# Stacked graph attention layers with layer norms over nodes and edges

A Trainium2 kernel in raw Bass, and a series of changes to it. Each change is traced through the code, then its result is given.

The kernel pads 25000 edges to `NG` = 49 groups of 512 and runs a chain of graph attention phases, with one hand-written instruction stream per engine. GpSimd gathers and scatters table rows through the index rows of `idx`, the sync engine moves dense rows, TensorE transposes and multiplies into eight PSUM banks, and VectorE and ScalarE do the scans, softmaxes and norms. Inside a phase, `groups`, `pipeline` and `at_tiles` walk the groups over ring buffers of four slots and double buffers, and `count`, `slot_done` and `Chain` wait on semaphores whose thresholds follow the group number. Between phases every engine drains, adds 1 to `phase` and waits for five arrivals per barrier, except that GpSimd's first arrival is a bare `arrive`.

## The inputs

The reference program's inputs, by name, type and shape:

~~~text
x: float32 [50000, 128]
src: int32 [25000]
dst: int32 [25000]
edge_attr_64: float32 [25000, 64]
L0_gnn_W1: float32 [128, 64]
L0_gnn_al1: float32 [4, 16]
L0_gnn_ar1: float32 [4, 16]
L0_gnn_b1: float32 [64]
L0_gnn_W2: float32 [64, 128]
L0_gnn_al2: float32 [1, 128]
L0_gnn_ar2: float32 [1, 128]
L0_gnn_b2: float32 [128]
L1_gnn_W: float32 [128, 128]
L1_gnn_b: float32 [128]
L2_gnn_W1: float32 [192, 128]
L2_gnn_b1: float32 [128]
L2_gnn_W2: float32 [128, 128]
L2_gnn_b2: float32 [128]
L2_gnn_Wm: float32 [128, 128]
L2_gnn_bm: float32 [128]
L2_gnn_Wx: float32 [128, 128]
L2_gnn_bx: float32 [128]
L2_gnn_Ws: float32 [128, 128]
L2_gnn_bs: float32 [128]
L3_gnn_W: float32 [128, 128]
L3_gnn_att: float32 [1, 256]
L3_gnn_bias: float32 [128]
~~~

## The kernel

This version passes the check below. Parts that the changes do not touch are left out, as marked.

~~~python
from contextlib import ExitStack
import concourse.bass as bass
from concourse import mybir
F32 = mybir.dt.float32
BF16 = mybir.dt.bfloat16
I32 = mybir.dt.int32
U32 = mybir.dt.uint32
U8 = mybir.dt.uint8
ALU = mybir.AluOpType
ACT = mybir.ActivationFunctionType
X = mybir.AxisListType.X
P = 128
N, E, F = 50000, 25000, 128
HEADS, HID = 4, 16
HF = HEADS * HID
FW = HF + HEADS
PW = FW + HEADS
HW = HF + 1
EF = 64
GT = 4
GE = GT * P
NG = -(-E // GE)
NT = NG * GT
CH = 2 * P
NQ = NT * P // CH
EP = NT * P
RING = 4
BODIES = NG // RING
NJ = N // P
NTAIL = N - NJ * P
DK = 8
DH = DK // 2
DP = 4
DC = NG * DK
DTAIL = NJ - (2 * NG - 1) * DH
DLAST = NJ - (NG - 1) * DK
SKIP = 1 << 16
BIG = 1.0e38
FAR = -3.0e38
EPS = 1e-5
SLOPE = 0.2
assert NG % RING == 1 and NQ * 2 == NT and 0 < DLAST < DK and DK * F == 2 * GE
def program(nc, x, src, dst, ea, W1, al1, ar1, b1, W2, al2, ar2, b2, L1W, L1b,
            M1, m1, M2, m2, Mm, bm, Mx, bx, Ms, bs, W3, att, b4, out):
    def dram(name, shape, dt=F32):
        return nc.dram_tensor(name, shape, dt, kind="Internal").ap()
# ... lines 47 to 55 left out
    with ExitStack() as ctx:
        def sb(name, shape, dt=F32):
            return ctx.enter_context(nc.sbuf_tensor(name, shape, dt))
        def sem(name):
            return ctx.enter_context(nc.semaphore(name))
        bank = [ctx.enter_context(nc.psum_tensor(f"bank{n}", [P, 512], F32)) for n in range(8)]
# ... lines 62 to 84 left out
        BB = sb("BB", [P, 16])
# ... lines 86 to 113 left out
        SRC, DST, LAST, FIRST = range(4)
# ... lines 115 to 118 left out
        def part(start, n):
            return big[:, start * GE:start * GE + n]
# ... lines 121 to 126 left out
        MX = part(2, 2 * GE).rearrange("p (s e) -> p s e", s=2)
# ... lines 128 to 131 left out
        xload = sb("xload", [P, 2, GT, F])
        xloadf = xload[:, :, :, :].rearrange("p r t f -> p r (t f)")
        ring = sb("ring", [P, RING, 2, GT, F])
        ringf = ring[:, :, :, :, :].rearrange("p r a t f -> p r a (t f)")
        outr = sb("outr", [P, RING, GT, F])
        outf = outr[:, :, :, :].rearrange("p r t f -> p r (t f)")
        xT = sb("xT", [P, 2, 2, GE])
        xlast = sb("xlast", [P, DK, F])
        msg = sb("msg", [P, 2, GT, F])
        G = sb("G", [P, 2, GE])
        z = sb("z", [P, 2, GT, F])
        hT = sb("hT", [P, 2, 3, GE])
        blocks = [t.rearrange("p n -> p n") for t in (
            msg[:, :, :, :].rearrange("p s t f -> p (s t f)"), G[:, :, :].rearrange("p s e -> p (s e)"),
            z[:, :, :, :].rearrange("p s t f -> p (s t f)"), xload[:, :, :, :].rearrange("p s t f -> p (s t f)"),
            outf[:, 0:2, :].rearrange("p s e -> p (s e)"), outf[:, 2:4, :].rearrange("p s e -> p (s e)"),
            big[:, NT * FW:NT * FW + 2 * GE],
            xT[:, 0, :, :].rearrange("p n e -> p (n e)"), xT[:, 1, :, :].rearrange("p n e -> p (n e)"),
            hT[:, 0, 0:2, :].rearrange("p n e -> p (n e)"), hT[:, 1, 0:2, :].rearrange("p n e -> p (n e)"))]
        wide = [blocks[n].rearrange("p (h c) -> p h c", h=HEADS) for n in (0, 1, 2, 9, 4, 5, 6)]
        kf = [t.rearrange("p (k f) -> p k f", f=F) for t in blocks]
        y = (kf[0:2], kf[2:4])
        y4 = [xT[:, n // 2, n % 2, :].rearrange("p (k f) -> p k f", f=F) for n in range(RING)]
        s23 = kf[7]
        xin = (kf[6], kf[9], kf[10], xlast[:])
        dxT = blocks[0][:, 0:DP * F]
        waste = (kf[1], kf[2])
        stat = blocks[3][:, 0:2 * DC].rearrange("p (c n) -> p c n", n=2)
        cross = sb("cross", [P, DC, 4])
        temps = [blocks[n][:, h * GE:h * GE + DC] for n in (7, 8) for h in range(2)]
        rates = cv[:, :, :].rearrange("p n c -> p (n c)")[:, 0:4 * DC].rearrange("p (n c) -> p n c", n=4)
        rate4 = cross[:, :, 0]
        rate = sb("rate", [P, RING, 4, DK])
        sd = sb("sd", [P, DK])
        epsc = sb("epsc", [P, 1])
        stats = sb("stats", [P, DK, 6])
        mv = sb("mv", [P, 2, DK, 2])
        rn = sb("rn", [P, 2, GT, 2])
        dots = sb("dots", [P, GT, 2])
        dotv = sb("dotv", [P, 2, DK - DP, 4])
        logit = sb("logit", [P, NT, 1])
        alpha = sb("alpha", [P, NT, HEADS])
        own = sb("own", [P, NT])
        carry = sb("carry", [P, 4, HEADS])
        R1 = G
        idle = sem("idle")
        phase = sem("phase")
        sems = {}
        def sem_of(name):
            if name not in sems:
                sems[name] = sem(name)
            return sems[name]
        def S(name):
            return sem_of(shared(name)[0])
        SHARED = {
            "in": (4, {"a": 2 * GT * 16, "c": GT * 16, "e": GT * 16, "g": GT * 16}),
            "out": (4, {"a": 16, "d": 16, "e": 16, "f": 16, "g": 16}),
            "sc": (4, {"b": GT * 16, "d": GT * 16, "f": GT * 16, "h": GT * 16}),
            "ld": (2, {"d": 16, "e": 16, "g": 16, "h": 16}),
            "tr": (1, {"a": 1, "b": 1, "d": 1, "e": 1, "f": 1, "h": 1}),
            "scan": (1, {"b": 1, "d": 1, "e": 1, "h": 1}),
            "mm": (1, {"a": 1, "b": 1, "d": 1, "e": 1, "h": 1}),
            "z": (1, {"d": 1, "e": 1, "f": 1, "h": 1}),
            "din": (4, {"n": 32, "m": 32}),
            "var": (1, {"d": 1, "e": 1, "f": 1, "h": 1}),
            "sd": (1, {"d": 1, "e": 1, "f": 1, "h": 1}),
            "bn": (1, {"d": 1, "e": 1, "f": 1, "h": 1}),
            "rc": (1, {"d": 1, "e": 1, "f": 1, "h": 1}),
            "st": (1, {"d": 1, "e": 1, "f": 1, "h": 1}),
            "row": (1, {"b": 1, "d": 1, "e": 1, "f": 1, "h": 1}),
            "msg": (1, {"b": 1, "d": 1, "f": 1, "h": 1}),
        }
        def shared(name):
            tag, _, kind = name.partition("_")
            slot = kind[-1] if kind[-1:].isdigit() else ""
            kind = kind[:-1] if slot else kind
            ways, users = SHARED.get(kind, (0, {}))
            if tag not in users or bool(slot) != (ways > 1):
                return name, 0
            uses = len(range(int(slot), NG, ways)) if slot else NG
            start = 0
            for t, per in users.items():
                if t == tag:
                    return "g_" + kind + slot, start
                start += per * uses
        def wait(eng, name, n):
            sem_name, start = shared(name)
            eng.wait_ge(sem_of(sem_name), n + start)
            if eng is nc.sync and not isinstance(n, int):
                pause(eng)
        def pause(eng):
            eng.sem_inc(idle, 1)
        phases = {}
        def arrive(eng):
            phases[eng] = phases.get(eng, 0) + 1
            eng.drain().then_inc(phase, 1)
        def barrier(eng):
            arrive(eng)
            eng.wait_ge(phase, 5 * phases[eng])
        def groups(eng, step):
            for j in range(RING):
                step(0, j)
            with eng.Fori(1, BODIES) as i:
                for j in range(RING):
                    step(i, j)
            step(BODIES, 0)
        def pipeline(eng, stages, between=()):
            least, most = min(lag for lag, _ in stages), max(lag for lag, _ in stages)
            def fixed(g):
                for lag, stage in stages:
                    if 0 <= g - lag < NG:
                        stage((g - lag) // RING, (g - lag) % RING)
            for g in range(least, RING):
                fixed(g)
            parts = max(len(between), 1)
            for n in range(parts):
                with eng.Fori(1 + (BODIES - 1) * n // parts, 1 + (BODIES - 1) * (n + 1) // parts) as i:
                    for j in range(RING):
                        for lag, stage in stages:
                            stage(i + (j - lag) // RING, (j - lag) % RING)
                if between:
                    between[n]()
            for g in range(NG - 1, NG + most):
                fixed(g)
        def count(eng, name, i, j, lag=0, per=1):
            n = RING * i + j + 1 - lag
            if isinstance(n, int) and n <= 0:
                return
            wait(eng, name, n * per)
        def slot_done(eng, name, i, j, per, lag=0):
            n = i + 1 - lag
            if isinstance(n, int) and n <= 0:
                return
            wait(eng, f"{name}{j}", n * per)
        class Chain:
            def __init__(self, eng, name):
                self.eng, self.sem, self.n, self.base, self.per = eng, S(name), 0, 0, None
            def at(self, i, j):
                if self.per is None and not (i == 0 and j == 0 and isinstance(i, int)):
                    self.per = self.n
                if self.per is not None:
                    assert self.n == self.per, (self.n, self.per)
                    self.base = (RING * i + j) * self.per
                self.n = 0
            def do(self, ins):
                ins.then_inc(self.sem, 1)
                self.n += 1
                return ins
            def hold(self):
                self.eng.wait_ge(self.sem, self.base + self.n)
            def link(self, ins):
                self.do(ins)
                self.hold()
        def four(g):
            return bass.ds(g * GT, GT)
        def col(v):
            return v.rearrange("(p a) -> p a", a=1)
        def rowof(v):
            return v.rearrange("(a n) -> a n", a=1)
        FULL = E // CH
        REST = E - FULL * CH
        def prep_sync(sp):
            w = S("weights")
            loads = [
                (W1x[:, 0:HF], W1), (W2_s[0:HF, :], W2), (W2_s[HF:HF + 1, :], rowof(b2)), (raw[:], L1W),
                (M1a[:], M1[0:F, :]), (M1b[:], M1[F:F + EF, :]), (M2_s[:], M2), (Mm_s[:], Mm), (Mx_s[:], Mx),
                (Ms_s[:], Ms), (W3_s[:], W3),
                (bias[:, 0, :], b2.partition_broadcast(P)), (bias[:, 1, :], L1b.partition_broadcast(P)),
                (bias[:, 2, :], bm.partition_broadcast(P)), (bias[:, 3, :], b4.partition_broadcast(P)),
# ... lines 301 to 322 left out
            for to, frm in loads:
                sp.dma_start(to, frm).then_inc(w, 16)
            prep_sync.loads = len(loads)
            sp.wait_ge(S("cont_made"), 2)
            sp.dma_start(cont_d[0, :].rearrange("(q c) -> q c", c=CH), contb[0:NQ, 0, :]).then_inc(S("cont_out"), 16)
# ... lines 328 to 331 left out
        def prep_pool(pool):
            made = S("shapes")
            nc.gpsimd.memset(ident[:], 0.0).then_inc(made, 1)
            nc.gpsimd.memset(before[:], 1.0).then_inc(made, 1)
            nc.gpsimd.memset(after[:], 1.0).then_inc(made, 1)
            pool.wait_ge(made, 3)
            nc.gpsimd.affine_select(out=ident[:], in_=ident[:], compare_op=ALU.not_equal, fill=1.0, base=0,
                                    pattern=[[-1, P]], channel_multiplier=1).then_inc(made, 1)
            nc.gpsimd.affine_select(out=before[:], in_=before[:], compare_op=ALU.is_gt, fill=0.0, base=0,
                                    pattern=[[1, NQ]], channel_multiplier=-1).then_inc(made, 1)
            nc.gpsimd.affine_select(out=after[:], in_=after[:], compare_op=ALU.is_gt, fill=0.0, base=0,
                                    pattern=[[-1, NQ]], channel_multiplier=1).then_inc(made, 1)
        def prep_tensor(pe):
            pe.wait_ge(S("shapes"), 6)
            pe.wait_ge(S("ends"), 1)
            nc.tensor.transpose(bank[5][0:NQ, 0:NQ], cv[0:NQ, 1, 0:1].to_broadcast([NQ, NQ]), ident[0:NQ, 0:NQ])
            nc.tensor.transpose(bank[5][0:NQ, P:P + NQ], cv[0:NQ, 1, CH - 1:CH].to_broadcast([NQ, NQ]),
# ... lines 349 to 354 left out
            for m in range(6):
                if m % 2 == 0 and m:
                    pe.wait_ge(S("torow"), m)
                for r in range(2):
                    ins = nc.tensor.transpose(bank[m % 2][:, r * P:r * P + NQ],
                                              rowsrc[m][0:NQ, r * P:(r + 1) * P], ident[0:NQ, 0:NQ])
                ins.then_inc(S("rowps"), 1)
            pe.wait_ge(S("torow"), 6)
            pe.wait_ge(S("weights"), 16 * LOADS)
            nc.tensor.transpose(bank[0][:, 0:P], raw[:], ident[:])
# ... lines 365 to 382 left out
        def prep_vector(v):
# ... lines 384 to 394 left out
            q = slice(0, NQ)
            v.sem_inc(S("ends"), 1)
            c.do(v.tensor_tensor(first[:], cv[:, 1, :], cv[:, 8, :], ALU.not_equal))
            c.do(v.tensor_tensor(last[:], cv[:, 1, :], cv[:, 9, :], ALU.not_equal))
# ... lines 399 to 422 left out
            c.hold()
            v.sem_inc(S("links"), 1)
            v.wait_ge(S("degc"), 1)
            c.link(v.tensor_copy(carry[q, 0, 0:2], bank[6][q, 0:2]))
# ... lines 427 to 431 left out
            for n, m in ((3, last), (4, first)):
                c.link(v.scalar_tensor_tensor(cv[:, n, :], cv[:, 1, :], -float(SKIP), m[:], ALU.add, ALU.mult))
                c.link(v.tensor_scalar(cv[:, n, :], cv[:, n, :], float(SKIP), None, ALU.add))
            v.sem_inc(S("tomake"), 1)
            for m in range(6):
                v.wait_ge(S("rowps"), m + 1)
                to = idx[:, m, GT:GT + NT] if m < 4 else (lastR if m == 4 else invR)[:, :]
                to = to.rearrange("p (q r) -> p r q", r=2)
                v.tensor_copy(to, bank[m % 2][:, 0:2 * P].rearrange("p (r q) -> p r q", r=2)[:, :, 0:NQ]) \
                    .then_inc(S("torow"), 1)
            v.wait_ge(S("torow"), 6)
            v.memset(ones[:], 1.0)
            v.memset(epsc[:], EPS)
# ... lines 445 to 459 left out
            c.hold()
            v.sem_inc(S("biasc"), 1)
            v.wait_ge(S("wt"), 1)
            c.do(v.tensor_copy(L1T[:], bank[0][:, 0:P]))
# ... lines 464 to 466 left out
            c.hold()
            v.sem_inc(S("attb"), 1)
            v.wait_ge(S("bt"), 1)
            c.link(v.tensor_scalar(bT[:], bank[1][:, :].rearrange("p (n m) -> p n m", n=4)[:, :, 0], 1.0 / F, None,
# ... lines 471 to 473 left out
            c.hold()
            v.sem_inc(S("bcols"), 1)
            v.wait_ge(S("m3"), 1)
            c.do(v.tensor_copy(m3c[:], bank[7][:, 0:1]))
# ... lines 478 to 481 left out
            v.tensor_scalar(b1c[:, 1:2], b1c[:, 0:1], 0.0, None, ALU.min).then_inc(S("b1min"), 1)
            c.do(v.tensor_scalar(b1c[:, 2:3], b1c[:, 0:1], 0.0, None, ALU.max))
            v.wait_ge(S("b1exp"), 1)
            c.hold()
# ... lines 486 to 491 left out
        def prep_scalar(a):
            a.wait_ge(S("b1min"), 1)
            nc.scalar.activation(b1c[:, 3:4], b1c[:, 1:2], ACT.Exp).then_inc(S("b1exp"), 1)
        LOADS = 26
        def at_tiles(step):
            for g in range(NG):
                step(g // RING, g % RING)
        def gather(pool, to, table, kind, g, done):
            for c in range(GT):
# ... lines 501 to 508 left out
        def norm_stats(v, tag):
            def stage(i, j):
                s = j % 2
                count(v, tag + "_z", i, j)
                for k in range(GT):
                    ins = v.bn_stats(stats[:, k, :], z[:, s, k, :])
                ins.then_inc(S(tag + "_bn"), 1)
            return stage
        def norm_var(v, tag):
            def stage(i, j):
                count(v, tag + "_bn", i, j)
                pause(v)
                for k in range(GT):
                    ins = v.bn_aggr(mv[:, 0, k, :], stats[:, k, :])
                ins.then_inc(S(tag + "_var"), 1)
            return stage
        def norm_rate(v, tag):
            def stage(i, j):
                count(v, tag + "_sd", i, j)
                count(v, tag + "_row", i, j, 2)
                v.reciprocal(rn[:, j % 2, :, 0], sd[:, 0:GT]).then_inc(S(tag + "_rc"), 1)
            return stage
        def norm_shift(v, tag, masked=False):
            def stage(i, j):
                s = j % 2
                count(v, tag + "_rc", i, j)
                v.scalar_tensor_tensor(rn[:, s, :, 1], mv[:, 0, 0:GT, 0], -1.0, rn[:, s, :, 0], ALU.mult, ALU.mult) \
                    .then_inc(S("e_rm" if masked else tag + "_st"), 1)
            return stage
        def norm_mask(v):
            def stage(i, j):
                s = j % 2
                count(v, "e_rm", i, j)
                v.tensor_tensor(rn[:, s], rn[:, s], lastR[:, four(RING * i + j)].unsqueeze(2).to_broadcast([P, GT, 2]),
                                ALU.mult).then_inc(S("e_st"), 1)
            return stage
        def norm_sqrt(a, tag, i, j):
            count(a, tag + "_var", i, j)
            nc.scalar.activation(sd[:, 0:GT], mv[:, 0, 0:GT, 1], ACT.Sqrt, bias=epsc[:]).then_inc(S(tag + "_sd"), 1)
# ... lines 548 to 552 left out
        Q = slice(0, NQ)
# ... lines 554 to 589 left out
        def softmax_vector(v, turn, nh, work, spread, guard, to):
            c = Chain(v, f"sm{turn}_dve")
            lg, fm, bm_, ee, fs, bs_, tot = (work[n] for n in range(7))
            def flat(t):
                return t[Q].rearrange("p h c -> p (h c)")
# ... lines 595 to 600 left out
            def back(ap):
                return ap[:, ::-1]
            if spread is not None:
# ... lines 604 to 610 left out
                c.link(v.tensor_tensor_scan(o, d0, d1, 0.0, ALU.mult, ALU.add))
                v.sem_inc(S("sm_ownscan"), 1)
                v.wait_ge(S("sm_owncarry"), turn)
                c.link(v.tensor_copy(carry[Q, 3, 0:1], bank[3][Q, 0:1]))
# ... lines 615 to 624 left out
            c.hold()
            c.link(v.scalar_tensor_tensor(flat(lg), flat(lg), SLOPE, flat(lg), ALU.mult, ALU.max))
            scans(fm, penf, lg, -BIG, ALU.add, ALU.max, False)
            scans(bm_, penb, lg, -BIG, ALU.add, ALU.max, True)
            c.hold()
            v.sem_inc(S("sm_max"), 1)
            v.wait_ge(S("sm_maxrow"), turn + 1)
            for n, pen, b in ((0, linkbp, 4), (1, linkfp, 5)):
# ... lines 633 to 636 left out
            for n in range(2):
                c.do(v.tensor_reduce(carry[Q, n, 0:nh], tot[Q, :, n * P:n * P + NQ], X, ALU.max))
            c.link(v.tensor_tensor(flat(fm), flat(fm), flat(bm_), ALU.max))
            for n, edge in ((0, headp), (1, tailp)):
                for h in range(nh):
                    c.do(v.scalar_tensor_tensor(fm[Q, h, :], edge[Q, :], carry[Q, n, h:h + 1], fm[Q, h, :],
                                                ALU.add, ALU.max))
                c.hold()
            c.link(v.tensor_tensor(flat(lg), flat(lg), flat(fm), ALU.subtract))
            v.sem_inc(S("sm_centred"), 1)
            v.wait_ge(S("sm_exp"), turn + 1)
            scans(fs, keepf, ee, 0.0, ALU.mult, ALU.add, False)
            scans(bs_, keepb, ee, 0.0, ALU.mult, ALU.add, True)
            c.hold()
            v.sem_inc(S("sm_sum"), 1)
            c.link(v.tensor_tensor(flat(tot), flat(fs), flat(ee), ALU.subtract))
            c.link(v.tensor_tensor(flat(tot), flat(tot), flat(bs_), ALU.add))
# ... lines 654 to 664 left out
            c.link(v.tensor_tensor(flat(ee), flat(ee), flat(fs), ALU.mult))
            v.sem_inc(S("sm_alpha"), 1)
            v.wait_ge(S("sm_back"), turn + 1)
            for r in range(2):
# ... lines 669 to 671 left out
        def softmax_scalar(a, turn, nh, work):
            a.wait_ge(S("sm_centred"), turn + 1)
            nc.scalar.activation(work[3][Q].rearrange("p h c -> p (h c)"), work[0][Q].rearrange("p h c -> p (h c)"),
                                 ACT.Exp).then_inc(S("sm_exp"), 1)
# ... lines 676 to 678 left out
        def is_last(i):
            return isinstance(i, int) and i == BODIES
        def dense_load(sp, tag, i, j):
            if not is_last(i):
# ... lines 683 to 686 left out
        def stat_load(sp):
            def stage(i, j):
                count(sp, "n_dotv", i, j, RING)
                count(sp, "n_dtr", i, j, RING)
                dense_load(sp, "n", i, j)
            return stage
        def stat_turn(i, j):
            wait(nc.tensor, f"n_din{j}", 32 * (i + 1))
# ... lines 695 to 706 left out
        def stat_columns(i, j):
            count(nc.scalar, "n_dtr", i, j)
            count(nc.scalar, "n_dmm", i, j, 1)
            nc.scalar.activation(dxT, bank[0][:, 0:DP * F], ACT.Copy).then_inc(S("n_dxT"), 1)
        def statistics(v):
            def stage(i, j):
                s = j % 2
                cols = bass.ds((RING * i + j) * DK, DK)
                wait(v, f"n_din{j}", 32 * (i + 1))
                count(v, "n_moments", i, j, 1)
                for k in range(DK):
                    ins = v.bn_stats(stats[:, k, :], xin[j][:, k, :])
                ins.then_inc(S("n_seen"), 1)
                count(v, "n_cross", i, j, 2)
                for k in range(DP, DK):
                    for n in range(4):
                        at = (k - DP) * 4 + n
                        ins = v.tensor_tensor_reduce(waste[at // DK][:, at % DK, :], xin[j][:, k, :], biasc[:, n, :],
                                                     1.0 / F, 0.0, ALU.mult, ALU.add, dotv[:, s, k - DP, n:n + 1])
                ins.then_inc(S("n_dotv"), 1)
                count(v, "n_dmm", i, j)
                pause(v)
                v.tensor_copy(cross[:, bass.ds((RING * i + j) * DK, DP), :],
                              bank[4 + s][:, 0:4 * DP].rearrange("p (k n) -> p k n", n=4)).then_inc(S("n_dots"), 1)
                count(v, "n_dotv", i, j)
                pause(v)
                v.tensor_copy(cross[:, bass.ds((RING * i + j) * DK + DP, DK - DP), :], dotv[:, s]) \
                    .then_inc(S("n_cross"), 1)
                count(v, "n_seen", i, j)
                count(v, "n_stat", i, j, 2)
                pause(v)
                for k in range(DK):
                    ins = v.bn_aggr(mv[:, s, k, :], stats[:, k, :])
                ins.then_inc(S("n_moments"), 1)
                count(v, "n_moments", i, j)
                pause(v)
                v.tensor_copy(stat[:, cols, :], mv[:, s]).then_inc(S("n_stat"), 1)
            return stage
        def rates_vector(v):
            c = Chain(v, "rates_dve")
            var, w, r, root = temps
            def layer(n):
                def step():
                    c.hold()
                    c.link(v.scalar_tensor_tensor(var, cross[:, :, n], 2.0, w if n else stat[:, :, 1],
                                                  ALU.mult, ALU.add))
                    v.tensor_scalar(var, var, BB[:, 5 * n:5 * n + 1], None, ALU.add).then_inc(S("rates_var"), 1)
                    v.wait_ge(S("rates_root"), n + 1)
                    here = (rates[:, 0, :], r, rates[:, 3, :], rate4)[n]
                    c.link(v.reciprocal(here, rates[:, 2, :] if n == 1 else root))
                    for m in range(n + 1, 4):
                        c.do(v.scalar_tensor_tensor(cross[:, :, m], cross[:, :, m], BB[:, 4 * n + m:4 * n + m + 1],
                                                    here, ALU.add, ALU.mult))
                    if n < 3:
                        c.link(v.tensor_tensor(w, here, here, ALU.mult))
                        c.do(v.tensor_tensor(w, w, var, ALU.mult))
                    if n == 0:
                        c.do(v.scalar_tensor_tensor(rates[:, 1, :], stat[:, :, 0], -1.0, here, ALU.mult, ALU.mult))
                    if n == 2:
                        c.do(v.tensor_tensor(here, here, r, ALU.mult))
                    c.hold()
                return step
            return [layer(n) for n in range(4)]
        def rates_scalar(a):
            var, root = temps[0], temps[3]
            def layer(n):
                def step():
                    a.wait_ge(S("rates_var"), n + 1)
                    if n == 2:
                        a.wait_ge(S("rates_root"), 2)
                    nc.scalar.activation(rates[:, 2, :] if n == 1 else root, var, ACT.Sqrt, bias=epsc[:]) \
                        .then_inc(S("rates_root"), 1)
                return step
            return [layer(n) for n in range(4)]
        def last_columns(t, i, j, tag):
# ... lines 782 to 805 left out
        def last_ended(sp, tag):
            for j in range(RING):
                wait(sp, f"{tag}_out{j}", 32 * (BODIES + (j == 0)))
        def last_sum(v, tag):
            def stage(i, j):
                count(v, tag + "_y", i, j, RING)
                pause(v)
                start = (RING * i + j) * DH + (NG * DH if tag == "q" else 0)
                v.tensor_copy(rate[:, j, 0, 0:DH], rate4[:, bass.ds(start, DH)]).then_inc(S(tag + "_rate"), 1)
                wait(v, f"{tag}_in{j}", 32 * (i + 1))
                v.tensor_tensor(ring[:, j, 1], ring[:, j, 1], biasc[:, 3:4, :].to_broadcast([P, DH, F]), ALU.add) \
                    .then_inc(S(tag + "_s"), 1)
            return stage
        def last_rows(a, tag):
            def stage(i, j):
                slot_done(a, tag + "_out", i, j, 32, 1)
                count(a, tag + "_rate", i, j)
                count(a, tag + "_s", i, j)
                for k in range(DH):
                    ins = nc.scalar.activation(y4[j][:, k, :], ring[:, j, 1, k, :], ACT.Copy,
                                               scale=rate[:, j, 0, k:k + 1])
                ins.then_inc(S(tag + "_y"), 1)
            return stage
        def a_pool(pool):
            def step(i, j):
                count(pool, "a_tr", i, j, RING)
                slot_done(pool, "a_out", i, j, 16, 1)
                gather(pool, lambda c: ring[:, j, 0, c, :], x, SRC, RING * i + j, S(f"a_in{j}"))
                gather(pool, lambda c: ring[:, j, 1, c, :], x, DST, RING * i + j, S(f"a_in{j}"))
            at_tiles(step)
# ... lines 836 to 864 left out
        def a_scalar(a):
# ... lines 866 to 883 left out
            for j in range(RING):
                wait(a, f"a_out{j}", 16 * (BODIES + (j == 0)))
        def a_vector(v):
            pipeline(v, [(0, statistics(v))])
            wait(v, "a_feat", NG)
            v.tensor_tensor(feat[:, :, HF:FW], feat[:, :, HF:FW], alpha[:], ALU.add)
        def edge_row(t, g):
            return t[bass.ds(g, 1)].rearrange("a p f -> (a p) f")
# ... lines 892 to 910 left out
        def next_of(i, j):
            return (i, j + 1) if j + 1 < RING else (i + 1, 0)
# ... lines 913 to 922 left out
        def weighing(v, tag, frm, width, heads, rev=False):
            def stage(i, j):
                count(v, tag + "_tr", i, j, 2)
                pause(v)
                weigh(v, i, j, frm, width, heads, rev).then_inc(S(tag + "_msg"), 1)
            return stage
        def scanning(v, tag, width, rev=False):
            def stage(i, j):
                s = j % 2
                count(v, tag + "_tr", i, j)
                if not (isinstance(i, int) and i == 0 and j == 0):
                    count(v, tag + "_scan", i, j, 1)
                count(v, tag + "_mm", i, j, 2)
                scan_sum(v, tag, i, j, width, bank[s][0:width, :], G, rev).then_inc(S(tag + "_scan"), 1)
            return stage
        def b_vector(v):
            def split(i, j):
                s = j % 2
                count(v, "b_scan", i, j)
                v.tensor_scalar(hT[0:HF, s, 0, :], G[0:HF, s, :], b1c[:, 0:1], 0.0, ALU.add, ALU.max)
                v.tensor_scalar(hT[0:HF, s, 1, :], G[0:HF, s, :], b1c[:, 0:1], 0.0, ALU.add, ALU.min) \
                    .then_inc(S("b_min"), 1)
# ... lines 945 to 952 left out
        def turning(pe, tag, width):
            def stage(i, j):
                s = j % 2
                count(pe, tag + "_msg", i, j)
                count(pe, tag + "_scan", i, j, 2)
                pause(pe)
                for c in range(GT):
                    ins = nc.tensor.transpose(bank[s][0:width, c * P:(c + 1) * P], msg[:, s, c, 0:width], ident[:])
                ins.then_inc(S(tag + "_tr"), 1)
            return stage
        def b_tensor(pe):
            def project(i, j):
# ... lines 965 to 985 left out
        def b_pool(pool):
            def step(i, j):
                count(pool, "b_row", i, j)
                scatter(pool, lambda c: outr[:, j, c, 0:HW], hidden_t, LAST, RING * i + j, S(f"b_sc{j}"))
            at_tiles(step)
            for j in range(RING):
                wait(pool, f"b_sc{j}", GT * 16 * (BODIES + (j == 0)))
        def c_pool(pool):
            def step(i, j):
                count(pool, "c_copy", i, j, RING)
                gather(pool, lambda c: ring[:, j, 0, c, 0:HW], hidden_t, SRC, RING * i + j, S(f"c_in{j}"))
            at_tiles(step)
        def c_vector(v):
            def first_sum(i, j):
# ... lines 1000 to 1025 left out
        def spread_bias(n):
            return biasc[:, n:n + 1, :].to_broadcast([P, DK, F])
        def c_sync(sp):
            def load(i, j):
                count(sp, "m_y1", i, j, RING)
                dense_load(sp, "m", i, j)
            def store(n, name):
                def stage(i, j):
                    s = j % 2
                    count(sp, f"m_{name}", i, j)
                    if name == "y3":
                        count(sp, "m_y3b", i, j)
                    done = S(f"m_{name}_out{s}")
                    if not is_last(i):
                        sp.dma_start(mains[n][:, bass.ds((RING * i + j) * DK, DK), :], y[n][s]).then_inc(done, 32)
                    else:
                        sp.dma_start(mains[n][:, NJ - DLAST:NJ, :], y[n][s][:, 0:DLAST, :]).then_inc(done, 16)
                        sp.dma_start(tables[n][NJ * P:N, :], y[n][s][0:NTAIL, DLAST, :]).then_inc(done, 16)
                return stage
            pipeline(sp, [(0, load), (3, store(0, "y1")), (4, store(1, "y3"))])
            for name in ("y1", "y3"):
                for s in range(2):
                    wait(sp, f"m_{name}_out{s}", 32 * len(range(s, NG, 2)))
        def c_scalar(a):
            def copy(i, j):
# ... lines 1051 to 1105 left out
        def attend_scalar(a, tag, stored):
            def step(i, j):
                s = j % 2
                norm_sqrt(a, tag, i, j)
                if stored:
                    last_rows(a, "p")(i, j)
                count(a, tag + "_st", i, j)
                slot_done(a, tag + "_sc", i, j, GT * 16, 1)
                if stored:
                    slot_done(a, tag + "_out", i, j, 16, 1)
                norm_apply(z[:, s], outr[:, j], rn[:, s]).then_inc(S(tag + "_row"), 1)
            groups(a, step)
        def attend_pool(pool, tag, table, kind, rev):
            def step(i, j):
                g = RING * i + j
                count(pool, tag + "_row", i, j)
                scatter(pool, lambda c: outr[:, j, c, :], table, kind, NG - 1 - g if rev else g, S(f"{tag}_sc{j}"))
            at_tiles(step)
            for j in range(RING):
                wait(pool, f"{tag}_sc{j}", GT * 16 * (BODIES + (j == 0)))
        def linear_sync(sp, tag, table, to, rev, used, more=None, last=None):
            def load(i, j):
# ... lines 1128 to 1147 left out
            if to is not None:
                for j in range(RING):
                    wait(sp, f"{tag}_out{j}", 16 * (BODIES + (j == 0)))
        def e_pool(pool):
            def step(i, j):
                count(pool, "e_tr", i, j, RING)
                gather(pool, lambda c: ring[:, j, 0, c, :], x1_t, SRC, RING * i + j, S(f"e_in{j}"))
            at_tiles(step)
        def e_tensor(pe):
            def turn(i, j):
# ... lines 1158 to 1192 left out
        def e_scalar(a):
            def step(i, j):
                s = j % 2
                norm_sqrt(a, "e", i, j)
                last_rows(a, "q")(i, j)
                count(a, "e_st", i, j)
                slot_done(a, "e_out", i, j, 16, 1)
                norm_apply(z[:, s], outr[:, j], rn[:, s]).then_inc(S("e_row"), 1)
            groups(a, step)
        eaR = ring[:, 0:2, 1, :, 0:EF]
        def f_sync(sp):
# ... lines 1204 to 1228 left out
            for j in range(RING):
                wait(sp, f"f_out{j}", 16 * (BODIES + (j == 0)))
        def f_tensor(pe):
            def turn(i, j):
# ... lines 1233 to 1306 left out
            def root(i, j):
                norm_sqrt(a, "f", i, j)
# ... lines 1309 to 1315 left out
        def f_vector(v):
            v.memset(eaR[:, 0], 0.0).then_inc(S("f_pad"), 1)
            def scale(i, j):
                norm_rate(v, "f")(i, j)
                norm_shift(v, "f")(i, j)
# ... lines 1321 to 1337 left out
            def totals(i, j):
# ... lines 1339 to 1348 left out
                ini = FAR if start else MX[:, 1 - s, 0:1]
                v.tensor_tensor_scan(MX[:, s, ::-1], neg[:, s, :], hT[:, s, 1, ::-1], ini, ALU.add, ALU.max) \
                    .then_inc(S("f_max"), 1)
            def columns(i, j):
# ... lines 1353 to 1366 left out
        def g_pool(pool):
            def step(i, j):
                slot_done(pool, "g_out", i, j, 16, 1)
                count(pool, "g_dot", i, j, RING)
                gather(pool, lambda c: ring[:, j, 0, c, :], x3_t, SRC, RING * i + j, S(f"g_in{j}"))
            at_tiles(step)
        def g_vector(v):
            c = Chain(v, "g_dve")
            def step(i, j):
                s = j % 2
                g = RING * i + j
                c.at(i, j)
                wait(v, f"g_ld{s}", 16 * (2 * i + j // 2 + 1))
                slot_done(v, "g_in", i, j, GT * 16)
                for n in range(2):
                    for k in range(GT):
                        frm = ring[:, j, 0, k, :] if n else xload[:, s, k, :]
                        c.do(v.tensor_tensor_reduce(msg[:, n, k, :], frm, attb[:, n, :], 1.0, 0.0, ALU.mult, ALU.add,
                                                    dots[:, k, n:n + 1]))
                c.hold()
                pause(v)
                v.tensor_copy(own[:, four(g)], dots[:, 0:GT, 0])
                v.tensor_copy(logit[:, four(g), 0], dots[:, 0:GT, 1]).then_inc(S("g_dot"), 1)
                count(v, "g_dot", i, j)
            groups(v, step)
        def g_sync(sp):
            def load(i, j):
                s = j % 2
                count(sp, "g_dot", i, j, 2)
                sp.dma_start(xloadf[:, s, :], edge_row(x3_e, RING * i + j)).then_inc(S(f"g_ld{s}"), 16)
            load(0, 0)
            def step(i, j):
                if not is_last(i):
                    load(*next_of(i, j))
                slot_done(sp, "g_in", i, j, GT * 16)
                sp.dma_start(edge_row(xs_e, RING * i + j), ringf[:, j, 0, :]).then_inc(S(f"g_out{j}"), 16)
            groups(sp, step)
            for j in range(RING):
                wait(sp, f"g_out{j}", 16 * (BODIES + (j == 0)))
        block = ctx.enter_context(nc.Block())
        @block.sync
        def _(sp):
            prep_sync(sp)
            assert prep_sync.loads == LOADS
            barrier(sp)
            a_sync(sp)
            barrier(sp)
            barrier(sp)
            c_sync(sp)
            barrier(sp)
            barrier(sp)
            linear_sync(sp, "d", xd_e, x1_e, False, "_z", last="p")
            barrier(sp)
            linear_sync(sp, "e", x1_e, x2_e, False, "_z", last="q")
            barrier(sp)
            f_sync(sp)
            barrier(sp)
            g_sync(sp)
            barrier(sp)
            linear_sync(sp, "h", x3_e, None, True, "_z", xs_e)
            barrier(sp)
        @block.gpsimd
        def _(pool):
            prep_pool(pool)
            arrive(pool)
            pool.wait_ge(S("torow"), 2)
            a_pool(pool)
            barrier(pool)
            b_pool(pool)
            barrier(pool)
            c_pool(pool)
            barrier(pool)
            barrier(pool)
            attend_pool(pool, "d", x1_t, LAST, False)
            barrier(pool)
            e_pool(pool)
            barrier(pool)
            attend_pool(pool, "f", x3_t, FIRST, True)
            barrier(pool)
            g_pool(pool)
            barrier(pool)
            attend_pool(pool, "h", out, FIRST, True)
            barrier(pool)
        @block.tensor
        def _(pe):
            prep_tensor(pe)
            barrier(pe)
            a_tensor(pe)
            barrier(pe)
            softmax_tensor(pe, 0, HEADS, feat[:, :, HF:FW], wide, None)
            b_tensor(pe)
            barrier(pe)
            barrier(pe)
            softmax_tensor(pe, 1, 1, logit[:, :, 0:1], slim, (last,))
            barrier(pe)
            attend_tensor(pe, "d", HF, W2_s, 0)
            barrier(pe)
            e_tensor(pe)
            barrier(pe)
            f_tensor(pe)
            barrier(pe)
            barrier(pe)
            softmax_tensor(pe, 2, 1, logit[:, :, 0:1], slim, (first,))
            attend_tensor(pe, "h", P, W3_s, 1)
            barrier(pe)
        @block.scalar
        def _(a):
            prep_scalar(a)
            barrier(a)
            a_scalar(a)
            barrier(a)
            softmax_scalar(a, 0, HEADS, wide)
            b_scalar(a)
            barrier(a)
            c_scalar(a)
            barrier(a)
            softmax_scalar(a, 1, 1, slim)
            barrier(a)
            attend_scalar(a, "d", True)
            barrier(a)
            e_scalar(a)
            barrier(a)
            f_scalar(a)
            barrier(a)
            barrier(a)
            softmax_scalar(a, 2, 1, slim)
            attend_scalar(a, "h", False)
            barrier(a)
        @block.vector
        def _(v):
            prep_vector(v)
            barrier(v)
            a_vector(v)
            barrier(v)
            softmax_vector(v, 0, HEADS, wide, None, None, alpha[:, :, 0:HEADS])
            b_vector(v)
            barrier(v)
            c_vector(v)
            barrier(v)
            softmax_vector(v, 1, 1, slim, (last,), None, alpha[:, :, 0:1])
            barrier(v)
            attend_vector(v, "d", feat, HF, False)
            barrier(v)
            e_vector(v)
            barrier(v)
            f_vector(v)
            barrier(v)
            g_vector(v)
            barrier(v)
            softmax_vector(v, 2, 1, slim, (first,), 1e-16, alpha[:, :, 0:1])
            attend_vector(v, "h", None, P, True)
            barrier(v)
_INS = ['x', 'src', 'dst', 'edge_attr_64', 'L0_gnn_W1', 'L0_gnn_al1', 'L0_gnn_ar1', 'L0_gnn_b1', 'L0_gnn_W2',
# ... lines 1520 to 1522 left out
def kernel(**inputs):
    import numpy as _np
    import concourse.bacc as _bacc
    from concourse import mybir as _mybir
    from concourse.bass_utils import run_bass_kernel_spmd as _run
    nc = _bacc.Bacc("TRN2", target_bir_lowering=False, num_devices=1)
    arrays, args = {}, []
    for name in _INS:
        a = _np.ascontiguousarray(inputs[name])
        arrays[f"in_{name}_dram"] = a
        args.append(nc.dram_tensor(f"in_{name}_dram", a.shape, _mybir.dt.from_np(a.dtype), kind="ExternalInput").ap())
    args.append(nc.dram_tensor("out_0_dram", (N, F), _mybir.dt.float32, kind="ExternalOutput").ap())
# ... lines 1535 to 1538 left out
~~~

## The check

Each version is built for the chip and then run in the instruction-level simulator with its race detector on. The run must end, and the outputs must be finite and agree with the reference within bounds. A version can fail by a data race (a PSUM bank conflict among them), a semaphore race, a deadlock, NaN or inf, wrong values, a read of memory that it has not written, or a refusal by the build. The simulator fills memory that was never written with NaN and refuses most reads of bytes that still belong to an earlier tile.

## Change 1, to the kernel above

~~~diff
--- before.py
+++ after.py
@@ -174,7 +174,6 @@
         own = sb("own", [P, NT])
         carry = sb("carry", [P, 4, HEADS])
         R1 = G
-        idle = sem("idle")
         phase = sem("phase")
         sems = {}
         def sem_of(name):
@@ -220,7 +219,7 @@
             if eng is nc.sync and not isinstance(n, int):
                 pause(eng)
         def pause(eng):
-            eng.sem_inc(idle, 1)
+            pass
         phases = {}
         def arrive(eng):
             phases[eng] = phases.get(eng, 0) + 1
@@ -229,30 +228,18 @@
             arrive(eng)
             eng.wait_ge(phase, 5 * phases[eng])
         def groups(eng, step):
-            for j in range(RING):
-                step(0, j)
-            with eng.Fori(1, BODIES) as i:
-                for j in range(RING):
-                    step(i, j)
-            step(BODIES, 0)
+            for g in range(NG):
+                step(g // RING, g % RING)
         def pipeline(eng, stages, between=()):
             least, most = min(lag for lag, _ in stages), max(lag for lag, _ in stages)
-            def fixed(g):
+            parts = len(between)
+            ends = {RING * (1 + (BODIES - 1) * (n + 1) // parts): between[n] for n in range(parts)}
+            for g in range(least, NG + most):
+                if g in ends:
+                    ends[g]()
                 for lag, stage in stages:
                     if 0 <= g - lag < NG:
                         stage((g - lag) // RING, (g - lag) % RING)
-            for g in range(least, RING):
-                fixed(g)
-            parts = max(len(between), 1)
-            for n in range(parts):
-                with eng.Fori(1 + (BODIES - 1) * n // parts, 1 + (BODIES - 1) * (n + 1) // parts) as i:
-                    for j in range(RING):
-                        for lag, stage in stages:
-                            stage(i + (j - lag) // RING, (j - lag) % RING)
-                if between:
-                    between[n]()
-            for g in range(NG - 1, NG + most):
-                fixed(g)
         def count(eng, name, i, j, lag=0, per=1):
             n = RING * i + j + 1 - lag
             if isinstance(n, int) and n <= 0:
~~~

This change unrolls the `Fori` loops of `groups` and `pipeline` into Python loops over all groups, empties `pause` and drops the `idle` semaphore. Two things are to be checked: whether every `between` callback still runs after the same stage calls as before, and whether `count`, `slot_done` and `Chain.at` yield the same semaphore thresholds when `i` is always a plain integer.

`BODIES` is 12, and `rates_vector` and `rates_scalar` each return four callbacks. The old loops ended before bodies 3, 6, 9 and 12, which is before steps 12, 24, 36 and 48. The keys of `ends` are `RING` times the same bounds, and `ends[g]()` is called before any stage call of step g. Every callback keeps its place, the last one just before step `NG - 1`. An empty `between` makes `range(parts)` empty, so nothing is divided by zero. For g = 4i + j, `(g - lag) // RING` equals `i + (j - lag) // RING`.

`groups` visits 4 + 44 + 1 = 49 index pairs, the same as `range(NG)`. `count` asks for 4i + j + 1 - lag and `slot_done` for i + 1 - lag, whether i is a register or an integer; the early return drops only waits with n at zero or below, which ask for nothing of the current phase. `Chain.at` fixes `per` at group 1; in `g_vector` it is 8, so `base` is 8g. The offsets from `shared` depend on names, the `SHARED` table and `NG` alone. No printed line waits on `idle`, so every threshold and order stands.

Verdict: it passes the check.

Result: the version passed the check.

## Change 2, to the kernel above

~~~diff
--- before.py
+++ after.py
@@ -1429,7 +1429,6 @@
         def _(pool):
             prep_pool(pool)
             arrive(pool)
-            pool.wait_ge(S("torow"), 2)
             a_pool(pool)
             barrier(pool)
             b_pool(pool)
~~~

This change deletes the `pool.wait_ge(S("torow"), 2)` that stood between `arrive(pool)` and `a_pool(pool)`. Two things are to be checked: whether the first gathers of `a_pool` read the SRC and DST rows of `idx` only after the copies in `prep_vector` have written them, and whether `prep_pool`'s `shapes` waits and `arrive`, which does not wait on `phase`, order GpSimd behind those copies.

`SRC, DST, LAST, FIRST = range(4)` makes SRC and DST rows 0 and 1 of `idx`. VectorE fills them with the `v.tensor_copy(to, ...)` of m = 0 and m = 1, each adding 1 to `torow`. On GpSimd, `step(0, 0)` calls `count(pool, "a_tr", i, j, RING)` with n = 1 - 4 = -3 and `slot_done(pool, "a_out", i, j, 16, 1)` with n = 0. Both return without a wait, so the SRC gather of group 0 issues at once.

`prep_pool` waits for `made` to reach 3, and those increments come from GpSimd's own three memsets. `shapes` orders the other direction: `prep_tensor` waits for 6 of it, then its transposes raise `rowps`, and only then do VectorE's copies run. `arrive(pool)` drains GpSimd and adds 1 to `phase`; the wait on `phase` sits in `barrier`, which GpSimd first calls after `a_pool`.

The Trainium skill's page "Trainium Architecture — The Big Picture" says that engines synchronize only through semaphores. The gather's read of `idx` is thus unordered against every VectorE write to `idx`, which is a data race.

Verdict: it fails with a data race.

Result: the version failed with a data race.

~~~text
RaceCondition: Single-core race (core 0)
READ(idx) without proper synchronization with prior op WRITE(idx) which is DVE instruction #6, but this READ is only synchronized with DVE instructions through #0.
Prior Instruction I-10206 : DVE Memset out=[dt.int32@idx_set:[[816, 128], [1, 816]]] mode=Const constant=0  update:S[prep_dve]++1
Current Instruction I-1232 :  PL DMACopy out=[dt.float32@ring_set:[[4096, 128], [1, 128]]] in=[dt.float32@in_x_dram_set:[[128, 50000], [1, 128]], dt.uint32@idx_set+4:[[816, 128], [1, 1]], R[Pool_last_index_1230]] queue=qPoolDynamic mode=Copy oob_is_err=True cce_op=AluOpType.bypass single_packet=False ant_dge_precooked=False  update:S[g_in0]+=16
~~~

## Change 3, to the kernel above

~~~diff
--- before.py
+++ after.py
@@ -220,7 +220,7 @@
             if eng is nc.sync and not isinstance(n, int):
                 pause(eng)
         def pause(eng):
-            eng.sem_inc(idle, 1)
+            pass
         phases = {}
         def arrive(eng):
             phases[eng] = phases.get(eng, 0) + 1
~~~

This change empties `pause`, so `idle` is never incremented, while the `Fori` loops and all waits stay. Two things are to be checked: whether the build accepts consecutive loop-dependent waits, as in `statistics` and `turning`, with no `sem_inc` after them, and whether the instructions after each former `pause` stay ordered by their semaphore waits alone.

`norm_rate` already issues two `count` waits and then `v.reciprocal` with no `pause`, and `last_rows` issues three waits straight before its activations, inside the `Fori` loop of `groups`. `statistics` likewise goes from `wait(v, f"n_din{j}", 32 * (i + 1))` and `count(v, "n_moments", i, j, 1)` directly to `bn_stats`. The two waits of `turning`, and those of the sync engine, are the same `wait_ge` call with a loop-dependent threshold, and `norm_mask` already sets one straight before an instruction with a loop-dependent slice, so emptying `pause` brings in no form that VectorE does not already use.

`idle` is only ever incremented; no printed line waits on it, so its increments ordered nothing. Each former `pause` that is printed stands behind the wait that matters. In group g, the copy from `bank[4 + s]` needs `n_dmm` at g + 1, the copy of `dotv` needs `n_dotv` at g + 1, and `bn_aggr` needs `n_seen` at g + 1 and `n_stat` at g - 1. In `g_vector`, `c.hold()` waits for all eight reductions of the step.

The Trainium skill's page "VectorE: DVE Perf Modes" names a semaphore as one thing that makes a same-engine read after write safe, and those semaphores remain.

Verdict: it passes the check.

Result: the version passed the check.

## Change 4, on top of change 1

~~~diff
--- before.py
+++ after.py
@@ -174,6 +174,7 @@
         own = sb("own", [P, NT])
         carry = sb("carry", [P, 4, HEADS])
         R1 = G
+        idle = sem("idle")
         phase = sem("phase")
         sems = {}
         def sem_of(name):
@@ -1416,7 +1417,6 @@
         def _(pool):
             prep_pool(pool)
             arrive(pool)
-            pool.wait_ge(S("torow"), 2)
             a_pool(pool)
             barrier(pool)
             b_pool(pool)
~~~

This change declares the `idle` semaphore again, with `pause` still empty, and deletes GpSimd's wait for `torow` to reach 2 before `a_pool`. Two things are to be checked: whether the added `idle` still fits among the semaphores the kernel allocates, and whether the first gathers of `a_pool` are ordered after `prep_vector` writes the SRC and DST rows of `idx`.

`sem_of` keys its dictionary by name, and names are built from tag, kind and slot, never from the body number. Unrolling therefore created no extra semaphores, and `idle` beside `phase` brings the set to the one that the printed kernel allocates. It fits, and since `pause` is `pass`, nothing increments it.

`idx` rows 0 and 1, for SRC and DST, are written by VectorE: `prep_vector` copies them out of `bank[m % 2]` after `rowps` reaches m + 1, adding 1 to `torow` each time. GpSimd's stream now begins with `prep_pool`, `arrive(pool)`, `a_pool`. The first waits on `shapes` at 3, which GpSimd's own memsets supply. The second adds to `phase` and waits for no other engine. In the third, groups 0 to 3 give `count` n = -3 to 0 and `slot_done` n = 0, so eight `gather` calls issue with no wait.

The first of them reads the SRC row of `idx` while GpSimd has waited on no semaphore that VectorE raises. Its read and VectorE's writes to `idx` are unordered: a data race.

Verdict: it fails with a data race.

Result: the version failed with a data race.

~~~text
RaceCondition: Single-core race (core 0)
READ(idx) without proper synchronization with prior op WRITE(idx) which is DVE instruction #6, but this READ is only synchronized with DVE instructions through #0.
Prior Instruction I-18949 : DVE Memset out=[dt.int32@idx_set:[[816, 128], [1, 816]]] mode=Const constant=0  update:S[prep_dve]++1
Current Instruction I-2093 :  PL DMACopy out=[dt.float32@ring_set:[[4096, 128], [1, 128]]] in=[dt.float32@in_x_dram_set:[[128, 50000], [1, 128]], dt.uint32@idx_set+4:[[816, 128], [1, 1]], R[Pool_last_index_2091]] queue=qPoolDynamic mode=Copy oob_is_err=True cce_op=AluOpType.bypass single_packet=False ant_dge_precooked=False  update:S[g_in0]+=16
~~~

## Change 5, on top of change 3

~~~diff
--- before.py
+++ after.py
@@ -1429,7 +1429,6 @@
         def _(pool):
             prep_pool(pool)
             arrive(pool)
-            pool.wait_ge(S("torow"), 2)
             a_pool(pool)
             barrier(pool)
             b_pool(pool)
~~~

This change deletes GpSimd's wait for `torow` to reach 2 before `a_pool`, in the version whose `pause` is empty and whose `Fori` loops remain. Two things are to be checked: whether `arrive(pool)` and the waits inside `a_pool` hold its first gathers until `prep_vector` has filled the SRC and DST rows of `idx`, and whether `phase` still reaches the count each `barrier` expects.

`arrive(pool)` is `eng.drain().then_inc(phase, 1)`: it finishes GpSimd's own work and waits for no other engine. Inside `a_pool`, group 0 computes n = -3 for `a_tr` and n = 0 for `a_out`, and both helpers return on n <= 0. The first wait that the printed lines of `a_pool` make is in group 4, for `a_tr` at 1. So the SRC gather of group 0 starts straight after `prep_pool`, whose only wait is on its own three memsets. VectorE's copies into rows 0 and 1 of `idx` still need `rowps`, which TensorE raises only after `shapes` has reached 6, the count that `prep_pool` itself completes.

`phase` is untouched: GpSimd makes one `arrive` and nine `barrier` calls, the other four engines ten `barrier` calls each, so barrier k can reach 5k and the last 50. GpSimd's first wait on `phase`, for 10, comes after all of `a_pool`.

That leaves the read of `idx` by the first gather with no semaphore between it and any VectorE write to `idx`. GpSimd fetches rows of `x` through indices that may not be filled yet, a data race.

Verdict: it fails with a data race.

Result: the version failed with a data race.

~~~text
RaceCondition: Single-core race (core 0)
READ(idx) without proper synchronization with prior op WRITE(idx) which is DVE instruction #6, but this READ is only synchronized with DVE instructions through #0.
Prior Instruction I-10063 : DVE Memset out=[dt.int32@idx_set:[[816, 128], [1, 816]]] mode=Const constant=0  update:S[prep_dve]++1
Current Instruction I-1152 :  PL DMACopy out=[dt.float32@ring_set:[[4096, 128], [1, 128]]] in=[dt.float32@in_x_dram_set:[[128, 50000], [1, 128]], dt.uint32@idx_set+4:[[816, 128], [1, 1]], R[Pool_last_index_1150]] queue=qPoolDynamic mode=Copy oob_is_err=True cce_op=AluOpType.bypass single_packet=False ant_dge_precooked=False  update:S[g_in0]+=16
~~~
